# Layer-normalised input through two cross-attentions over one short context

A Trainium2 kernel in raw Bass, and a series of changes to it. Each change is traced through the code, then its result is given.

The kernel is written as one instruction block per engine, and the blocks are ordered against each other only by semaphores. A preparation phase turns and multiplies the weights in numbered jobs: `pe` fills `bank[n % 8]` and raises `job_done`, `act` takes the even jobs and `dve` the odd ones, and `taken` makes `pe` wait for take n - 8 before it reuses a bank. Weights, keys and values are split into a high and a low part, so that three products stand in for one wide product. The main phase walks tiles of 512 positions over two batch entries: normalise, project, score against the context, divide, run the second attention and store. `sp` issues the loads and stores, and `pool` computes the inverse root for the normalisation and some of the low parts.

## The inputs

The reference program's inputs, by name, type and shape:

~~~text
x: float32 [2, 2048, 512]
ctx_1024: float32 [2, 77, 512]
itok_S_0_4092: int32 [2048]
L0_xattn_word_boundaries: int32 [65]
L0_xattn_ln_gamma: float32 [512]
L0_xattn_ln_beta: float32 [512]
L0_xattn_in_proj_w: float32 [1536, 512]
L0_xattn_in_proj_b: float32 [1536]
L0_xattn_out_w: float32 [512, 512]
L0_xattn_out_b: float32 [512]
L1_xattn_Wq: float32 [512, 512]
L1_xattn_bq: float32 [512]
L1_xattn_Wk: float32 [512, 512]
L1_xattn_bk: float32 [512]
L1_xattn_Wv: float32 [512, 512]
L1_xattn_bv: float32 [512]
L1_xattn_Wo: float32 [512, 512]
L1_xattn_bo: float32 [512]
~~~

## The kernel

This version passes the check below. Parts that the changes do not touch are left out, as marked.

~~~python
from contextlib import ExitStack
import concourse.bass as bass
from concourse import mybir
ALU = mybir.AluOpType
ACT = mybir.ActivationFunctionType
AX = mybir.AxisListType
F32 = mybir.dt.float32
F32R = mybir.dt.float32r
F16 = mybir.dt.float16
BF16 = mybir.dt.bfloat16
I32 = mybir.dt.int32
P = 128
EPS = 1e-5
def two_cross_attentions(
    nc: bass.Bass,
    x: bass.AP,
    ctx_in: bass.AP,
    char_bounds: bass.AP,
    word_bounds: bass.AP,
    gamma: bass.AP,
    beta: bass.AP,
    w_in: bass.AP,
# ... lines 23 to 34 left out
):
    B, S, D = x.shape
    J = ctx_in.shape[1]
    H = 16
    DH = D // H
    KT = D // P
    HPT = P // DH
    W = word_bounds.shape[0] - 1
    T = 512
    SUB = T // P
    QT = S // T
    NT = B * QT
    NCB = char_bounds.shape[0]
    CC = NCB // P
    SCALE0 = float(DH) ** -0.5
    SCALE1 = float(D // 8) ** -0.5
    GJ = HPT * J
    BJ = B * J
    NV = 9
    AHEAD = 2
    NPROB = HPT + AHEAD
# ... lines 56 to 58 left out
    with ExitStack() as ctx:
        def sem(name):
            return ctx.enter_context(nc.semaphore(name))
        def keep(name, shape, dt):
            return ctx.enter_context(nc.sbuf_tensor(name, shape, dt))
# ... lines 64 to 87 left out
        banks = ctx.enter_context(nc.psum_tensor("banks", [P, 8, 512], F32))
# ... lines 89 to 98 left out
        with ExitStack() as prep:
            def tmp(name, shape, dt):
                return prep.enter_context(nc.sbuf_tensor(name, shape, dt))
# ... lines 102 to 105 left out
            wk1_sb = w_in_sb[:, KT:2 * KT, :]
            w_out_sb = tmp("w_out_sb", [P, KT, D], F32)
            wq1_sb = tmp("wq1_sb", [P, KT, D], F32)
            wv1_sb = tmp("wv1_sb", [P, KT, D], F32)
            wT1 = tmp("wT1", [P, KT, D], F32)
            vw1 = wT1[0:J + 2, 0:B, :]
            ctx_sb = tmp("ctx_sb", [J, B, D], F32)
            bq1_cols = tmp("bq1_cols", [P, KT], F32)
            kT = tmp("kT", [P, KT, B, J], F32)
            kT_hi = tmp("kT_hi", [P, KT, B, J], F32R)
            kT_lo = tmp("kT_lo", [P, KT, B, J], F32R)
            vwT = kT[:, :, :, :].rearrange("p k b j -> p k (b j)")
            k1T = tmp("k1T", [P, KT, BJ], F32)
            m_f = tmp("m_f", [P, KT, B, J], F32)
            with ExitStack() as early:
                pick = early.enter_context(nc.sbuf_tensor("pick", [P, CC, 2 * W], BF16))
            v1T = tmp("v1T", [P, KT, BJ], F32)
            w2_f = tmp("w2_f", [P, KT, B, J], F32)
            vrows = tmp("vrows", [NV * KT, P], F32)
            gs = tmp("gs", [P, KT], F32)
            cb_i = tmp("cb_i", [CC, P], I32)
            cb_f = tmp("cb_f", [CC, P], F32)
# ... lines 128 to 130 left out
            widx = tmp("widx", [P, 2 * W], F32)
            widx2 = tmp("widx2", [P, 2 * W], F32)
            kcol = tmp("kcol", [P, CC], F32)
            wcol_i = tmp("wcol_i", [W, 4], I32)
            wcol = tmp("wcol", [W, 4], F32)
            ce_cs = tmp("ce_cs", [P, 1], F32)
            act_mark = tmp("act_mark", [P, 1], F32)
            beta_rows = tmp("beta_rows", [P, D], F32)
            p1ones = tmp("p1ones", [P, 2], F32)
            dve_mark = tmp("dve_mark", [P, 1], F32)
            cend = tmp("cend", [W, 1], F32)
            ge = tmp("ge", [W, 3, J], F32)
            rng = tmp("rng", [W, 3, J], F32)
            wT0 = tmp("wT0", [P, KT, D], F32)
            ctxT0 = tmp("ctxT0", [P, KT, BJ], F32)
            v0T = tmp("v0T", [P, KT, BJ], F32)
        with ExitStack() as last_only:
            rd_last = last_only.enter_context(nc.sbuf_tensor("rd_last", [P, 2, T], F32))
# ... lines 149 to 154 left out
        with ExitStack() as heads_only:
            prob = heads_only.enter_context(nc.sbuf_tensor("prob", [J, NPROB, T], F32))
# ... lines 157 to 165 left out
        with ExitStack() as z_only:
            z = z_only.enter_context(nc.sbuf_tensor("z", [P, SUB, D], F32))
# ... lines 168 to 191 left out
        pool_step = sem("pool_step")
        cb_ready = sem("cb_ready")
        gs_ready = sem("gs_ready")
        hi_done = sem("hi_done")
        wo_split = sem("wo_split")
        prep_lo = sem("prep_lo")
        qb_step = sem("qb_step")
        qb_step2 = sem("qb_step2")
        wq_split = sem("wq_split")
        k_split = sem("k_split")
        kdiag_done = sem("kdiag_done")
        v0T_done = sem("v0T_done")
        v0T_ready = sem("v0T_ready")
        v0_done = sem("v0_done")
# ... lines 206 to 252 left out
        def at(t, per, c):
            return t * per + c
        JCTX = 0
        JWK = JCTX + 2
        JV = JWK + KT
        JK = JV + 1
        JWQ = JK + KT
        JWQ1 = JWQ + KT
        JK1 = JWQ1 + KT
        JM = JK1 + KT
        JP = JM + KT
        JV1 = JP + 1
        JWO = JV1 + KT
        JVWT = JWO + KT
        JVW = JVWT + KT
        JW2 = JVW + B
        JCOL = JW2 + KT
        JC = JCOL + 1
        JWV = JC + 1
        NJ = JWV + KT
        assert JV % 2 == 0
        ACT_JOBS = (NJ + 1) // 2
        NCONST = 8 + KT + 2 * B
        SCORE_BANKS = [(0, 1, 7)[h % 3] for h in range(H - HPT)] + [0, 1] * (HPT // 2)
        TURN_BANKS = (7, 7, 0, 1)
        MAX_BANKS = (2, 7, 0, 1)
        V_BQ, V_BK, V_GAMMA, V_BETA, V_BOUT, V_BQ1, V_BK1, V_BV1, V_BV = range(NV)
        def taken(eng, n):
            if n % 2 == 0:
                eng.wait_ge(act_took, n // 2 + 1)
            else:
                eng.wait_ge(dve_took, n // 2 + 1)
        def vcol(v, k):
            return vcols[:, v * KT + k:v * KT + k + 1]
        block = ctx.enter_context(nc.Block())
        @block.sync
        def _(sp):
            w_in_v = w_in.rearrange("(t p) d -> p t d", p=P)
            def rows(dst, src, signal):
                sp.dma_start(dst[:, :, :], src.rearrange("(t p) d -> p t d", p=P)).then_inc(signal, 16)
            sp.dma_start(ctx_sb[:, :, :], ctx_in.rearrange("b j d -> j b d")).then_inc(s_ctx, 16)
            sp.dma_start(w_in_sb[:, KT:2 * KT, :], w_in_v[:, KT:2 * KT, :]).then_inc(s_wk, 16)
            vecs = [b_in[0:D], b_in[D:2 * D], gamma, beta, b_out, bq1, bk1, bv1, b_in[2 * D:3 * D]]
            for n, v in enumerate(vecs):
                sp.dma_start(vrows[n * KT:(n + 1) * KT, :], v.rearrange("(k p) -> k p", p=P)).then_inc(s_vec, 16)
            sp.dma_start(cb_i[:, :], char_bounds.rearrange("(c p) -> c p", p=P)).then_inc(s_vec, 16)
            sp.dma_start(w_in_sb[:, 0:KT, :], w_in_v[:, 0:KT, :]).then_inc(s_wq, 16)
            sp.dma_start(beta_rows[:, :], beta.rearrange("(o d) -> o d", o=1).broadcast_to([P, D])).then_inc(s_wq, 16)
            rows(wq1_sb, wq1, s_w1[0])
            wb = word_bounds.rearrange("(w o) -> w o", o=1)
            with nc.allow_non_contiguous_dma(reason="65 word boundaries, one per partition"):
                for dst, src in (((0, W, 0), (0, W)), ((0, W, 1), (1, W + 1)),
                                 ((0, 1, 2), (0, 1)), ((1, W, 2), (0, W - 1)),
                                 ((0, W - 1, 3), (2, W + 1)), ((W - 1, W, 3), (W, W + 1))):
                    sp.dma_start(wcol_i[dst[0]:dst[1], dst[2]:dst[2] + 1], wb[src[0]:src[1], :]).then_inc(s_word, 16)
            sp.dma_start(wb_i[:, :], word_bounds.rearrange("(o w) -> o w", o=1).broadcast_to([P, W + 1])).then_inc(s_word, 16)
            for sub in range(SUB):
                sp.dma_start(xs[0][:, sub, :], x_t[0, 0, :, sub]).then_inc(x_loaded[0][sub], 16)
            sp.wait_ge(job_done, JWK + KT)
            rows(wk1_sb, wk1, s_w1[1])
            rows(wv1_sb, wv1, s_w1[2])
            rows(w_out_sb, w_out, s_w1[3])
            sp.wait_ge(job_done, JWQ + KT)
            sp.wait_ge(qb_step, KT)
            rows(wo1_sb, wo1, s_w1[4])
            sp.dma_start(w_in_sb[:, 2 * KT:3 * KT, :], w_in_v[:, 2 * KT:3 * KT, :]).then_inc(s_wv, 16)
            sp.wait_ge(k_split, 1)
            for slot, src in enumerate((kT_hi, kT_hi, kT_lo)):
                for a in range(HPT):
                    for b in range(B):
                        sp.dma_start(kstack[DH * slot:DH * (slot + 1), b, a::HPT, :].bitcast(F32),
                                     src[DH * a:DH * (a + 1), :, b, :].bitcast(F32)).then_inc(s_kstack, 16)
            sp.wait_ge(job_done, JM + KT)
            for b in range(B):
                sp.dma_start(vw1[J:J + 1, b, :], bo1.rearrange("(o d) -> o d", o=1)).then_inc(s_bias1, 16)
# ... lines 328 to 330 left out
            def load(t_prev, q, s):
                for sub in range(SUB):
                    sp.wait_ge(x_stored[sub], at(t_prev, 16, 16))
                    sp.dma_start(xs[s][:, sub, :], x_t[s, q, :, sub]).then_inc(x_loaded[s][sub], 16)
# ... lines 335 to 344 left out
            def spread_max(t):
                sp.wait_ge(mrows_ready, at(t, 1, 1))
                for i in range(2):
                    sp.dma_start(qstack[96:P, i * H // 2:(i + 1) * H // 2, :].bitcast(F32),
                                 mrows[:, :].unsqueeze(1).broadcast_to([2 * H, H // 2, T])).then_inc(mrows_spread[i], 16)
            def store(t, q, s):
                for sub in range(SUB):
                    sp.wait_ge(out_ready, at(t, SUB, SUB + sub + 1))
                    sp.dma_start(out_t[s, q, :, sub], xs[s][:, sub, :]).then_inc(x_stored[sub], 16)
            stack(0, halves=2)
            spread_max(0)
            def tile(t, q, s, more=True, loads=True):
                if more:
                    stack(t + 1)
                    spread_max(t + 1)
                store(t, q, s)
                if loads:
                    load(t, q + 1, s)
# ... lines 363 to 370 left out
        def _(pool):
            n = 0
            def link(ins):
                nonlocal n
                n += 1
                ins.then_inc(pool_step, 1)
                pool.wait_ge(pool_step, n)
            consts = 0
            def ready(ins):
                nonlocal consts
                consts += 1
                ins.then_inc(const_ready, 1)
                pool.wait_ge(const_ready, consts)
# ... lines 384 to 407 left out
            def root(t):
                pool.wait_ge(veps_ready, at(t, 1, 1))
                pool.tensor_tensor(rstd[:, :], veps[:, :], mhalf[:, :], ALU.pow).then_inc(rstd_ready, 1)
# ... lines 411 to 414 left out
            with pool.Fori(0, NT - 1) as t:
                root(t + 1)
                for g in range(KT - 1):
                    pool.wait_ge(atthi_ready, at(t, KT, g + 1))
                    pool.tensor_tensor(attT_lo[:, g, :], att[:, g % 2, :], attT_hi[:, g, :],
                                       ALU.subtract).then_inc(attlo_ready, 1)
        @block.tensor
        def _(pe):
            def job(n):
                if n >= 8:
                    taken(pe, n - 8)
                return bank[n % 8]
            def turn_weight(n0, src, row0, k):
                b = job(n0 + k)
                for e in range(KT):
                    last = pe.transpose(b[:, e * P:(e + 1) * P], src[:, row0 + e, k * P:(k + 1) * P], ident[:, :])
                last.then_inc(job_done, 1)
            def product(n, terms, shape):
                b = job(n)
                for i, (l, r) in enumerate(terms):
                    last = pe.matmul(b[0:shape[0], 0:shape[1]], l, r, start=i == 0, stop=i == len(terms) - 1)
                last.then_inc(job_done, 1)
            def mf(k):
                return m_f[:, k, :, :].rearrange("p b j -> p (b j)")
            pe.wait_ge(const_ready, 1)
            pe.wait_ge(s_ctx, 16)
            for n in range(2):
                b = job(JCTX + n)
                for kk in range(2):
                    for bb in range(B):
                        k = 2 * n + kk
                        last = pe.transpose(b[:, kk * BJ + bb * J:kk * BJ + (bb + 1) * J],
                                            ctx_sb[:, bb, k * P:(k + 1) * P], ident[0:J, 0:J])
                last.then_inc(job_done, 1)
            pe.wait_ge(s_wk, 16)
            for k in range(KT):
# ... lines 451 to 454 left out
            pe.transpose(b[:, 0:NV * KT], vrows[:, :], ident[0:NV * KT, 0:NV * KT])
            pe.transpose(b[:, NV * KT:NV * KT + CC], cb_f[:, :], ident[0:CC, 0:CC]).then_inc(job_done, 1)
            for n in (JWK + 3, JWK + 2, JCTX, JCTX + 1):
                taken(pe, n)
            for m in range(KT):
                product(JK + m, [(wT1[:, k, m * P:(m + 1) * P], ctxT0[:, k, :]) for k in range(KT)], (P, BJ))
            pe.wait_ge(s_wq, 32)
            for k in range(KT):
                turn_weight(JWQ, w_in_sb, 0, k)
            pe.wait_ge(s_w1[0], 16)
            for k in range(KT):
                turn_weight(JWQ1, wq1_sb, 0, k)
            pe.wait_ge(s_w1[1], 16)
            for m in range(KT):
                product(JK1 + m, [(wk1_sb[:, k, m * P:(m + 1) * P], ctxT0[:, k, :]) for k in range(KT)], (P, BJ))
            taken(pe, JV)
            taken(pe, JK1 + 3)
            taken(pe, JK1 + 2)
            for m in range(KT):
                product(JM + m, [(wT1[:, k, m * P:(m + 1) * P], k1T[:, k, :]) for k in range(KT)], (P, BJ))
            pe.wait_ge(pick_ready, CC)
            b = job(JP)
            for c in range(CC):
                last = pe.matmul(b[:, 0:1], pick[:, c, :], cb_c[:, c:c + 1], start=c == 0, stop=c == CC - 1)
            last.then_inc(job_done, 1)
            pe.wait_ge(s_w1[2], 16)
            for m in range(KT):
                product(JV1 + m, [(wv1_sb[:, k, m * P:(m + 1) * P], ctxT0[:, k, :]) for k in range(KT)], (P, BJ))
            pe.wait_ge(s_w1[3], 16)
            for k in range(KT):
                turn_weight(JWO, w_out_sb, 0, k)
            taken(pe, JV1 + 3)
            taken(pe, JV1 + 2)
            pe.wait_ge(s_w1[4], 16)
            for m in range(KT):
                product(JVWT + m, [(wo1_sb[:, k, m * P:(m + 1) * P], v1T[:, k, :]) for k in range(KT)], (P, BJ))
            for m in range(KT):
                taken(pe, JVWT + m)
            for bb in range(B):
                b = job(JVW + bb)
                for k in range(KT):
                    last = pe.transpose(b[0:J, k * P:(k + 1) * P], vwT[:, k, bb * J:(bb + 1) * J], ident[:, :])
                last.then_inc(job_done, 1)
            taken(pe, JM + 3)
            taken(pe, JM + 2)
# ... lines 500 to 505 left out
            for bb in range(B):
                for k in range(KT):
                    pe.matmul(b[0:J, bb:bb + 1], m_f[:, k, bb, :], vcol(V_BOUT, k), start=k == 0, stop=False)
                for k in range(KT):
                    last = pe.matmul(b[0:J, bb:bb + 1], k1T[:, k, bb * J:(bb + 1) * J], bq1_cols[:, k:k + 1],
                                     start=False, stop=k == KT - 1)
            last.then_inc(job_done, 1)
            pe.wait_ge(s_wv, 16)
            for k in range(KT):
                turn_weight(JWV, w_in_sb, 2 * KT, k)
            def turn_z(t, sub, z_part=None):
                pe.wait_ge(z_ready, at(t, SUB, sub + 1))
                if sub == 1:
                    pe.wait_ge(zhi_ready, at(t, SUB, sub))
                    pe.wait_ge(zlo_ready, at(t, SUB, sub))
                b = bank[TURN_BANKS[sub]]
                for k in range(KT):
                    last = pe.transpose(b[:, k * P:(k + 1) * P], (z[:, sub] if z_part is None else z_part)[:, k * P:(k + 1) * P], ident[:, :])
                last.then_inc(z_turned, 1)
            def split3(o, lhs, rhs, ks, more=0):
                n, total = 0, 3 * len(ks) + more
                for k in ks:
                    for l, r in ((0, 0), (0, 1), (1, 0)):
                        last = pe.matmul(o, lhs(l, k), rhs(r, k), start=n == 0, stop=n == total - 1)
                        n += 1
                return last
# ... lines 532 to 539 left out
            def project_q(t, s, t_prev=None):
                pe.wait_ge(zlo_ready, at(t, SUB, SUB))
                pe.wait_ge(zhi_ready, at(t, SUB, SUB))
                for m in range(KT):
                    if m == 2 and t_prev is not None:
                        pe.wait_ge(rd_ready, at(t_prev, 1, 1))
                    if m == 3:
                        pe.wait_ge(qlo_ready, at(t, KT, 1))
                        pe.wait_ge(qhi_ready, at(t, KT, 1))
                    split3(bank[m % 3][:, :], lambda l, k: wq[l][:, k, m * P:(m + 1) * P],
                           lambda r, k: zt[r][:, k, :], range(KT)).then_inc(q_done, 1)
                pe.wait_ge(qlo_ready, at(t, KT, 2))
                pe.wait_ge(qhi_ready, at(t, KT, 2))
                split3(bank[1][0:J, :], lambda l, k: mm[l][:, k, s, :],
                       lambda r, k: zt[r][:, k, :], range(KT)).then_inc(s1z_done, 1)
# ... lines 555 to 567 left out
            def turn_max(t):
                pe.wait_ge(mx_ready, at(t, 1, 1))
                for sub in range(SUB):
                    last = pe.transpose(bank[1][0:2 * H, sub * P:(sub + 1) * P], mx2[:, sub, :], ident[:, :])
                last.then_inc(mx_turned, 1)
# ... lines 573 to 599 left out
            def second_scores(t, s):
                pe.wait_ge(max_taken, at(t + 1, SUB * KT, SUB * KT - 3))
                pe.wait_ge(attlo_ready, at(t, KT, KT))
                pe.wait_ge(atthi_ready, at(t, KT, KT))
                split3(bank[2][0:J, :], lambda l, k: w2[l][:, k, s, :],
                       lambda r, k: aT[r][:, k, :], range(KT)).then_inc(s1a_done, 1)
            def turn_second(t, s, more):
# ... lines 607 to 612 left out
                for sub in range(SUB):
                    last = pe.transpose(bank[0][:, sub * J:(sub + 1) * J], s1t[0:J, sub * P:(sub + 1) * P],
                                        ident[0:J, 0:J])
                last.then_inc(s1_turned, 1)
            def second_part(t, s, k):
                pe.wait_ge(attlo_ready, at(t, KT, k + 1))
                pe.wait_ge(atthi_ready, at(t, KT, k + 1))
                for l, r in ((0, 0), (0, 1), (1, 0)):
                    last = pe.matmul(bank[7][0:J, :], w2[l][:, k, s, :], aT[r][:, k, :],
                                     start=k == 0 and l + r == 0, stop=k == KT - 1 and l == 1)
                if k == KT - 1:
                    last.then_inc(s1a_done, 1)
            def out_part(t, sub, ks):
                for k in ks:
                    for l, r in ((0, 0), (0, 1), (1, 0)):
                        pe.matmul(bank[3 + sub][:, :], aT[l][:, k, sub * P:(sub + 1) * P], wo[r][:, k, :],
                                  start=k == 0 and l + r == 0, stop=False)
            def out_proj(t, sub):
                out_part(t, sub, range(KT))
            def turn_p1(t):
                pe.wait_ge(p1_ready, at(t, 1, 1))
                for sub in range(SUB):
                    last = pe.transpose(bank[7][0:J + 2, sub * P:(sub + 1) * P], p1[:, sub, :], ident[:, :])
                last.then_inc(p1_turned, 1)
            def second_out(t, s, sub):
                pe.wait_ge(p1Thi_ready, at(t, 1, 1))
                pe.wait_ge(p1Tlo_ready, at(t, 1, 1))
                part = slice(sub * P, (sub + 1) * P)
                pe.matmul(bank[3 + sub][:, :], p1T_hi[:, part], vw1_hi[:, s, :], start=False, stop=False)
                pe.matmul(bank[3 + sub][:, :], p1T_hi[:, part], vw1_lo[:, s, :], start=False, stop=False)
                pe.matmul(bank[3 + sub][:, :], p1T_lo[:, part], vw1_hi[:, s, :],
                          start=False, stop=True).then_inc(out_done, 1)
            def v0_transposed(m):
                for k in range(KT):
                    last = pe.matmul(bank[3 + m][:, 0:BJ], wT0[:, k, m * P:(m + 1) * P], ctxT0[:, k, :],
                                     start=k == 0, stop=k == KT - 1)
                last.then_inc(v0T_done, 1)
            taken(pe, NJ - 1 - (NJ - 1 - 7) % 8)
            turn_z(0, 0, att[:, 0])
            for n in range(NJ - 8, NJ):
                taken(pe, n)
            v0_transposed(0)
            turn_z(0, 1, att[:, 1])
            turn_z(0, 2, att[:, 0])
            turn_z(0, 3, att[:, 1])
            v0_transposed(1)
            pe.wait_ge(act_prepared, 1)
            pe.wait_ge(dve_prepared, 1)
            project_q(0, 0)
            max_scores(0, 0)
            v0_transposed(2)
            turn_max(0)
            v0_transposed(3)
            pe.wait_ge(v0T_ready, KT)
            for bb in range(B):
                for k in range(KT):
                    last = pe.transpose(bank[3 + bb][0:J, k * P:(k + 1) * P], v0T[:, k, bb * J:(bb + 1) * J],
                                        ident[:, :])
                last.then_inc(v0_done, 1)
            pe.wait_ge(v0_ready, B)
            pe.wait_ge(const_ready, NCONST)
# ... lines 674 to 730 left out
        def takes(n):
            b = bank[n % 8]
            for j0, dst in ((JWQ, wT0), (JWK, wT1), (JWV, wT0), (JWO, wT0), (JWQ1, wT1)):
                if j0 <= n < j0 + KT:
                    return dst[:, n - j0, :], b[:, :], None, None
            if JCTX <= n < JCTX + 2:
                k = 2 * (n - JCTX)
                return ctxT0[:, k:k + 2, :].rearrange("p k j -> p (k j)"), b[:, 0:2 * BJ], None, None
            if JVW <= n < JVW + B:
                return vw1[0:J, n - JVW, :], b[0:J, :], None, None
            for j0, dst, v, f in ((JK, kT, V_BK, None), (JK1, k1T, V_BK1, None), (JV1, v1T, V_BV1, None),
                                  (JM, m_f, None, SCALE1), (JW2, w2_f, None, None), (JVWT, vwT, None, None)):
                if j0 <= n < j0 + KT:
                    d = dst[:, n - j0]
                    if len(d.shape) == 3:
                        d = d.rearrange("p b j -> p (b j)")
                    return d, b[:, 0:BJ], None if v is None else vcol(v, n - j0), f
            if n == JCOL:
                return colm[:, :, :].rearrange("p b j -> p (b j)"), b[:, 0:BJ], None, None
            if n == JC:
                return c_col[:, :], b[0:J, 0:B], None, None
            if n == JP:
                return ce_cs[:, :], b[:, 0:1], None, None
        @block.scalar
        def _(act):
            def take(n):
                act.wait_ge(job_done, n + 1)
                if n == JV:
                    b = bank[JV % 8]
                    act.activation(cb_c[:, :], b[:, NV * KT:NV * KT + CC], ACT.Copy).then_inc(cb_ready, 1)
                    act.activation(vcols[:, :], b[:, 0:NV * KT], ACT.Copy).then_inc(act_took, 1)
                    return
                dst, src, bias, factor = takes(n)
                if bias is not None:
                    taken(act, JV)
                    act.activation(dst, src, ACT.Identity, bias=bias).then_inc(act_took, 1)
                else:
                    act.activation(dst, src, ACT.Copy, scale=1.0 if factor is None else factor)\
                       .then_inc(act_took, 1)
            def take_all(j0, j1):
                for n in range(j0 + j0 % 2, j1, 2):
                    take(n)
            take_all(JCTX, JWQ)
            for n in range(JK, JK + KT):
                taken(act, n)
            act.activation(kT_hi[:, :, :, :], kT[:, :, :, :], ACT.Copy).then_inc(hi_done, 1)
            take_all(JWQ, JWQ1)
            act.wait_ge(gs_ready, 1)
            for k in range(KT):
                taken(act, JWQ + k)
                act.activation(wqT_hi[:, k, :], wT0[:, k, :], ACT.Copy, scale=gs[:, k:k + 1]).then_inc(hi_done, 1)
            take_all(JWQ1, JK1)
            act.wait_ge(const_ready, 4)
            act.wait_ge(hi_done, 1)
            for b in range(B):
                for a in range(HPT):
                    rows = slice(DH * a, DH * (a + 1))
                    act.activation(kdiag_hi[rows, b, :, a * J:(a + 1) * J], kT_hi[rows, :, b, :], ACT.Copy)\
                       .then_inc(kdiag_done, 1)
            take_all(JK1, JP)
            for n in range(JM, JM + KT):
                taken(act, n)
            act.activation(m_hi[:, :, :, :], m_f[:, :, :, :], ACT.Copy).then_inc(hi_done, 1)
            take_all(JP, JWO)
            act.wait_ge(wq_split, KT)
            take_all(JWO, JVWT)
            act.wait_ge(k_split, 1)
            take_all(JVWT, JVW)
            for k in range(KT):
                taken(act, JWO + k)
                act.activation(woT_hi[:, k, :], wT0[:, k, :], ACT.Copy).then_inc(hi_done, 1)
            take_all(JVW, JW2)
            taken(act, JVW)
            taken(act, JVW + 1)
            act.wait_ge(s_bias1, 16 * 2 * B)
            act.activation(vw1_hi[:, :, :], vw1, ACT.Copy).then_inc(hi_done, 1)
            take_all(JW2, JCOL)
            for n in range(JW2, JW2 + KT):
                taken(act, n)
            act.activation(w2_hi[:, :, :, :], w2_f[:, :, :, :], ACT.Copy).then_inc(hi_done, 1)
            take_all(JCOL, JWV)
            act.wait_ge(wo_split, KT)
            take_all(JWV, NJ)
            act.wait_ge(act_took, ACT_JOBS)
            act.wait_ge(hi_done, 2 * KT + 4)
            act.activation(act_mark[:, :], vcols[:, 0:1], ACT.Copy).then_inc(act_prepared, 1)
            def z_high(t, sub):
                act.wait_ge(z_turned, at(t, SUB, sub + 1))
                act.activation(zT_hi[:, :, sub * P:(sub + 1) * P],
                               bank[TURN_BANKS[sub]][:, :].rearrange("p (k c) -> p k c", k=KT), ACT.Copy).then_inc(zhi_ready, 1)
            def q_high(t, s, before=None):
                for m in range(KT):
                    if before is not None and m >= 2:
                        att_high(before, m - 2)
                    act.wait_ge(q_done, at(t, KT, m + 1))
                    act.activation(q_hi[:, m, :], bank[m % 3][:, :], ACT.Identity,
                                   bias=q_bias[:, m:m + 1]).then_inc(qhi_ready, 1)
                act.wait_ge(s1z_done, at(t, 1, 1))
                act.activation(s1z[:, s, :], bank[1][0:J, :], ACT.Copy).then_inc(s1z_ready, 1)
            def max_rows(t):
                act.wait_ge(mx_turned, at(t, 1, 1))
                act.activation(mrows[:, :], bank[1][0:2 * H, :], ACT.Copy).then_inc(mrows_ready, 1)
            def att_high(t, g):
                act.wait_ge(att_ready, at(t, KT, g + 1))
                act.activation(attT_hi[:, g, :], att[:, g % 2, :], ACT.Copy).then_inc(atthi_ready, 1)
            act.wait_ge(s_kstack, 16 * 3 * HPT * B)
            act.wait_ge(dve_prepared, 1)
# ... lines 838 to 845 left out
            act.wait_ge(v0_done, 1)
            act.activation(v0[:, 0, :], bank[3][0:J, :], ACT.Copy).then_inc(v0_ready, 1)
            def tile(t, s, more=True):
                n, ns = t + 1, 1 - s
# ... lines 850 to 874 left out
                act.wait_ge(p1_turned, at(t, 1, 1))
                act.activation(p1T_hi[:, :], bank[7][0:J + 2, :], ACT.Copy).then_inc(p1Thi_ready, 1)
            with act.Fori(0, QT - 1) as i:
                for s in range(2):
# ... lines 879 to 882 left out
        def _(dve):
            nprep = 0
            def link(ins):
                nonlocal nprep
                nprep += 1
                ins.then_inc(prep_step, 1)
                dve.wait_ge(prep_step, nprep)
            def take(n):
                dve.wait_ge(job_done, n + 1)
                dst, src, bias, factor = takes(n)
                if bias is not None:
                    dve.tensor_scalar(dst, src, bias, None, ALU.add).then_inc(dve_took, 1)
                elif factor is not None:
                    dve.tensor_scalar(dst, src, factor, None, ALU.mult).then_inc(dve_took, 1)
                else:
                    dve.tensor_copy(dst, src).then_inc(dve_took, 1)
            cnt = [0]
            base = [0]
            def count(ins):
                cnt[0] += 1
                ins.then_inc(step, 1)
            def own(ins):
                count(ins)
                dve.wait_ge(step, base[0] + cnt[0])
            def own_all(instructions):
                for ins in instructions[:-1]:
                    count(ins)
                own(instructions[-1])
            def normalise(t, q, s):
                for sub in range(SUB):
                    dve.wait_ge(x_loaded[s][sub], at(q, 16, 16))
                    ins = dve.bn_stats(stats[:, sub, :], xs[s][:, sub, :])
                    if sub < SUB - 1:
                        count(ins)
                own(ins)
                even, odd = stats[:, :, 0:3], stats[:, :, 3:6]
                count(dve.tensor_tensor(mean[s][:, :], even[:, :, 1], odd[:, :, 1], ALU.add))
                count(dve.tensor_tensor(mdiff[:, :], even[:, :, 1], odd[:, :, 1], ALU.subtract))
                own(dve.tensor_tensor(veps[:, :], even[:, :, 2], odd[:, :, 2], ALU.add))
                count(dve.tensor_scalar(mean[s][:, :], mean[s][:, :], 0.5, None, ALU.mult))
                count(dve.tensor_tensor(mdiff[:, :], mdiff[:, :], mdiff[:, :], ALU.mult))
                own(dve.tensor_scalar(veps[:, :], veps[:, :], 1.0 / D, EPS, ALU.mult, ALU.add))
                dve.scalar_tensor_tensor(out=veps[:, :], in0=mdiff[:, :], scalar=0.25, in1=veps[:, :],
                                         op0=ALU.mult, op1=ALU.add).then_inc(veps_ready, 1)
                dve.wait_ge(rstd_ready, at(t, 1, 1))
                own(dve.reciprocal(std[s][:, :], rstd[:, :]))
            def z_part(t, s, sub, dst=None):
                dve.tensor_scalar(z[:, sub, :] if dst is None else dst, xs[s][:, sub, :], mean[s][:, sub:sub + 1], rstd[:, sub:sub + 1],
                                  ALU.subtract, ALU.mult).then_inc(z_ready, 1)
            def z_low(t, sub):
                dve.wait_ge(zhi_ready, at(t, SUB, sub + 1))
                part = slice(sub * P, (sub + 1) * P)
                dve.tensor_tensor(zT_lo[:, :, part], bank[TURN_BANKS[sub]][:, :].rearrange("p (k c) -> p k c", k=KT),
                                  zT_hi[:, :, part], ALU.subtract).then_inc(zlo_ready, 1)
            def q_low(t, m):
                dve.wait_ge(qhi_ready, at(t, KT, m + 1))
                dve.scalar_tensor_tensor(out=q_lo[:, m, :], in0=bank[m % 3][:, :], scalar=q_bias[:, m:m + 1],
                                         in1=q_hi[:, m, :], op0=ALU.add, op1=ALU.subtract).then_inc(qlo_ready, 1)
            def take_max(t, us=range(SUB * KT)):
                for u in us:
                    sub, g = u // KT, u % KT
                    dve.wait_ge(maxs_done, at(t, SUB * KT, u + 1))
                    dve.tensor_reduce(mx[:, sub, g * HPT:(g + 1) * HPT],
                                      bank[MAX_BANKS[u % KT]][:, 0:GJ].rearrange("p (a j) -> p a j", a=HPT), AX.X,
                                      ALU.max).then_inc(max_taken, 1)
            def split_max(t):
                dve.wait_ge(max_taken, at(t, SUB * KT, SUB * KT))
                own(dve.tensor_copy(mx_hr, mx))
                own(dve.tensor_copy(mx2[:, :, 0:H], mx_hr))
                dve.tensor_tensor(mx2[:, :, H:2 * H], mx, mx_hr, ALU.subtract).then_inc(mx_ready, 1)
            def one_hot():
                own(dve.tensor_scalar(begun[:, :], tok[:, :], wlo[:, :], None, ALU.is_ge))
                dve.scalar_tensor_tensor(out=onehot[0:W, :], in0=tok[:, :], scalar=whi[:, :], in1=begun[:, :],
                                         op0=ALU.is_lt, op1=ALU.mult).then_inc(onehot_ready, 1)
            def invert(t):
                dve.wait_ge(group_used, at(t, KT, KT))
                dve.reciprocal(rd[:, :], bank[2][:, :]).then_inc(rd_ready, 1)
            def divide_last(t, g):
# ... lines 961 to 965 left out
                if g >= 2:
                    dve.wait_ge(attlo_ready, at(t, KT, g - 1))
                dve.tensor_tensor(att[:, g % 2, :], bank[3 + g][:, :], rd_last[:, g % 2, :], ALU.mult).then_inc(att_ready, 1)
                if g in (1, 2):
                    att_low(t, g - 1)
            def divide(t, g):
                own(dve.stream_shuffle(att[:, g % 2, :], rd[:, :], [g] * DH))
                dve.tensor_tensor(att[:, g % 2, :], bank[3 + g][:, :], att[:, g % 2, :], ALU.mult).then_inc(att_ready, 1)
            def att_low(t, g):
                dve.wait_ge(atthi_ready, at(t, KT, g + 1))
                dve.tensor_tensor(attT_lo[:, g, :], att[:, g % 2, :], attT_hi[:, g, :],
                                  ALU.subtract).then_inc(attlo_ready, 1)
            def take_all(j0, j1):
                for n in range(j0 + 1 - j0 % 2, j1, 2):
                    take(n)
            def pick_chunks(c0, c1):
                for c in range(c0, c1):
                    dve.tensor_scalar(pick[:, c, :], widx[:, :], kcol[:, c:c + 1], None, ALU.is_equal)\
                       .then_inc(pick_ready, 1)
            take_all(JCTX, JV)
            dve.wait_ge(s_vec, 16 * (NV + 1))
            dve.tensor_scalar(cb_f[:, :], cb_i[:, :], 0, J, ALU.max, ALU.min).then_inc(cb_ready, 1)
            taken(dve, JV)
            dve.tensor_copy(bv_cols[:, :], vcols[:, V_BV * KT:(V_BV + 1) * KT]).then_inc(prep_lo, 1)
            dve.tensor_scalar(gs[:, :], vcols[:, V_GAMMA * KT:(V_GAMMA + 1) * KT], SCALE0, None,
                              ALU.mult).then_inc(gs_ready, 1)
            dve.wait_ge(s_wq, 32)
            for m in range(KT):
                dve.tensor_tensor(att[:, m % 2, :], w_in_sb[:, m, :], beta_rows[:, :], ALU.mult).then_inc(qb_step, 1)
                if m % 2:
                    take(JK + m - JK % 2)
                    dve.wait_ge(qb_step, m + 1)
                    dve.tensor_reduce(q_bias[:, m - 1:m + 1], att[:, :, :], AX.X, ALU.add).then_inc(qb_step2, 1)
                    dve.wait_ge(qb_step2, m // 2 + 1)
            link(dve.tensor_tensor(q_bias[:, :], q_bias[:, :], vcols[:, V_BQ * KT:(V_BQ + 1) * KT], ALU.add))
            link(dve.tensor_scalar(q_bias[:, :], q_bias[:, :], SCALE0, None, ALU.mult))
            dve.wait_ge(hi_done, 1)
            dve.tensor_tensor(kT_lo[:, :, :, :], kT[:, :, :, :], kT_hi[:, :, :, :], ALU.subtract).then_inc(k_split, 1)
            take_all(JWQ, JWQ1)
            dve.wait_ge(gs_ready, 1)
            for k in range(KT):
                dve.wait_ge(hi_done, 2 + k)
                dve.scalar_tensor_tensor(out=wqT_lo[:, k, :], in0=wT0[:, k, :], scalar=gs[:, k:k + 1],
                                         in1=wqT_hi[:, k, :], op0=ALU.mult, op1=ALU.subtract).then_inc(wq_split, 1)
            dve.wait_ge(const_ready, 6)
            dve.wait_ge(s_word, 16 * 7)
            link(dve.tensor_copy(wb32[:, :], wb_i[:, :]))
            dve.tensor_copy(widx[:, 0:W], wb32[:, 0:W])
            link(dve.tensor_scalar(widx[:, W:2 * W], wb32[:, 1:W + 1], 1.0, None, ALU.subtract))
            link(dve.tensor_scalar(widx2[:, :], widx[:, :], 0.0, float(NCB), ALU.is_lt, ALU.mult))
            link(dve.tensor_tensor(widx2[:, :], widx2[:, :], widx[:, :], ALU.add))
            link(dve.tensor_scalar(widx[:, :], widx2[:, :], 0.0, float(NCB - 1), ALU.max, ALU.min))
            take_all(JWQ1, JK1)
            pick_chunks(0, CC // 2)
            take_all(JK1, JM)
            pick_chunks(CC // 2, CC)
            dve.tensor_scalar(bq1_cols[:, :], vcols[:, V_BQ1 * KT:(V_BQ1 + 1) * KT], SCALE1, None, ALU.mult)\
               .then_inc(bq1_ready, 1)
            take_all(JM, JP)
            dve.wait_ge(hi_done, KT + 2)
            dve.tensor_tensor(m_lo[:, :, :, :], m_f[:, :, :, :], m_hi[:, :, :, :], ALU.subtract).then_inc(prep_lo, 1)
            dve.wait_ge(const_ready, 4)
            dve.wait_ge(k_split, 1)
            for b in range(B):
                for a in range(HPT):
                    rows = slice(DH * a, DH * (a + 1))
                    dve.tensor_copy(kdiag_lo[rows, b, :, a * J:(a + 1) * J], kT_lo[rows, :, b, :])\
                       .then_inc(kdiag_done, 1)
            take_all(JP, JWO)
            normalise(0, 0, 0)
            z_part(0, 0, 0, att[:, 0, :])
            z_part(0, 0, 1, att[:, 1, :])
            take_all(JWO, JVW)
            for k in range(KT):
                dve.wait_ge(hi_done, KT + 3 + k)
                dve.tensor_tensor(woT_lo[:, k, :], wT0[:, k, :], woT_hi[:, k, :], ALU.subtract).then_inc(wo_split, 1)
            take_all(JVW, JW2)
            link(dve.tensor_copy(wcol[:, :], wcol_i[:, :]))
            taken(dve, JP)
            link(dve.tensor_copy(cend[:, :], ce_cs[W:2 * W, :]))
            link(dve.tensor_copy(wlo[:, :], wcol[:, 0:1]))
            link(dve.tensor_copy(whi[:, :], wcol[:, 1:2]))
# ... lines 1048 to 1054 left out
            dve.tensor_copy(maskw[0:W, :], rng[:, 0, :]).then_inc(prep_lo, 1)
            dve.wait_ge(hi_done, 2 * KT + 3)
            dve.tensor_tensor(vw1_lo[:, :, :], vw1, vw1_hi[:, :, :], ALU.subtract).then_inc(prep_lo, 1)
            take_all(JW2, JCOL)
            dve.wait_ge(hi_done, 2 * KT + 4)
            dve.tensor_tensor(w2_lo[:, :, :, :], w2_f[:, :, :, :], w2_hi[:, :, :, :], ALU.subtract).then_inc(prep_lo, 1)
            take_all(JCOL, NJ)
            dve.wait_ge(prep_lo, 5)
            dve.wait_ge(kdiag_done, 2 * B * HPT)
            dve.wait_ge(wo_split, KT)
            dve.wait_ge(dve_took, NJ - ACT_JOBS)
            dve.memset(p1ones[:, :], 1.0).then_inc(out_ready, SUB)
            dve.wait_ge(out_ready, SUB)
# ... lines 1068 to 1089 left out
            NSTEP = 2 * (SUB + 6 + 1 + 2 * SUB + 1 + SUB + 2 + KT) + 3
# ... lines 1091 to 1155 left out
_INS = ["x", "ctx_1024", "itok_S_0_4092", "L0_xattn_word_boundaries", "L0_xattn_ln_gamma", "L0_xattn_ln_beta",
# ... lines 1157 to 1159 left out
def kernel(**inputs):
# ... lines 1161 to 1166 left out
    for name in _INS:
        a = _np.ascontiguousarray(inputs[name])
        arrays[f"in_{name}_dram"] = a
        args.append(nc.dram_tensor(f"in_{name}_dram", a.shape, _mybir.dt.from_np(a.dtype), kind="ExternalInput").ap())
    shape = tuple(inputs["x"].shape)
    args.append(nc.dram_tensor("out_0_dram", shape, _mybir.dt.float32, kind="ExternalOutput").ap())
# ... lines 1173 to 1176 left out
~~~

## The check

Each version is built for the chip and then run in the instruction-level simulator with its race detector on. The run must end, and the outputs must be finite and agree with the reference within bounds. A version can fail by a data race (a PSUM bank conflict among them), a semaphore race, a deadlock, NaN or inf, wrong values, a read of memory that it has not written, or a refusal by the build. The simulator fills memory that was never written with NaN and refuses most reads of bytes that still belong to an earlier tile.

## Change 1, to the kernel above

~~~diff
--- before.py
+++ after.py
@@ -109,7 +109,9 @@
             wv1_sb = tmp("wv1_sb", [P, KT, D], F32)
             wT1 = tmp("wT1", [P, KT, D], F32)
             vw1 = wT1[0:J + 2, 0:B, :]
-            ctx_sb = tmp("ctx_sb", [J, B, D], F32)
+            with ExitStack() as early:
+                ctx_sb = early.enter_context(nc.sbuf_tensor("ctx_sb", [J, B, D], F32))
+            pick = tmp("pick", [P, CC, 2 * W], BF16)
             bq1_cols = tmp("bq1_cols", [P, KT], F32)
             kT = tmp("kT", [P, KT, B, J], F32)
             kT_hi = tmp("kT_hi", [P, KT, B, J], F32R)
@@ -117,8 +119,6 @@
             vwT = kT[:, :, :, :].rearrange("p k b j -> p k (b j)")
             k1T = tmp("k1T", [P, KT, BJ], F32)
             m_f = tmp("m_f", [P, KT, B, J], F32)
-            with ExitStack() as early:
-                pick = early.enter_context(nc.sbuf_tensor("pick", [P, CC, 2 * W], BF16))
             v1T = tmp("v1T", [P, KT, BJ], F32)
             w2_f = tmp("w2_f", [P, KT, B, J], F32)
             vrows = tmp("vrows", [NV * KT, P], F32)
@@ -260,9 +260,9 @@
         JWQ1 = JWQ + KT
         JK1 = JWQ1 + KT
         JM = JK1 + KT
-        JP = JM + KT
-        JV1 = JP + 1
-        JWO = JV1 + KT
+        JV1 = JM + KT
+        JP = JV1 + KT
+        JWO = JP + 1
         JVWT = JWO + KT
         JVW = JVWT + KT
         JW2 = JVW + B
@@ -306,10 +306,10 @@
                                  ((0, W - 1, 3), (2, W + 1)), ((W - 1, W, 3), (W, W + 1))):
                     sp.dma_start(wcol_i[dst[0]:dst[1], dst[2]:dst[2] + 1], wb[src[0]:src[1], :]).then_inc(s_word, 16)
             sp.dma_start(wb_i[:, :], word_bounds.rearrange("(o w) -> o w", o=1).broadcast_to([P, W + 1])).then_inc(s_word, 16)
+            sp.wait_ge(job_done, JWK + KT)
+            rows(wk1_sb, wk1, s_w1[1])
             for sub in range(SUB):
                 sp.dma_start(xs[0][:, sub, :], x_t[0, 0, :, sub]).then_inc(x_loaded[0][sub], 16)
-            sp.wait_ge(job_done, JWK + KT)
-            rows(wk1_sb, wk1, s_w1[1])
             rows(wv1_sb, wv1, s_w1[2])
             rows(w_out_sb, w_out, s_w1[3])
             sp.wait_ge(job_done, JWQ + KT)
@@ -472,14 +472,14 @@
             taken(pe, JK1 + 2)
             for m in range(KT):
                 product(JM + m, [(wT1[:, k, m * P:(m + 1) * P], k1T[:, k, :]) for k in range(KT)], (P, BJ))
+            pe.wait_ge(s_w1[2], 16)
+            for m in range(KT):
+                product(JV1 + m, [(wv1_sb[:, k, m * P:(m + 1) * P], ctxT0[:, k, :]) for k in range(KT)], (P, BJ))
             pe.wait_ge(pick_ready, CC)
             b = job(JP)
             for c in range(CC):
                 last = pe.matmul(b[:, 0:1], pick[:, c, :], cb_c[:, c:c + 1], start=c == 0, stop=c == CC - 1)
             last.then_inc(job_done, 1)
-            pe.wait_ge(s_w1[2], 16)
-            for m in range(KT):
-                product(JV1 + m, [(wv1_sb[:, k, m * P:(m + 1) * P], ctxT0[:, k, :]) for k in range(KT)], (P, BJ))
             pe.wait_ge(s_w1[3], 16)
             for k in range(KT):
                 turn_weight(JWO, w_out_sb, 0, k)
@@ -787,11 +787,11 @@
                     rows = slice(DH * a, DH * (a + 1))
                     act.activation(kdiag_hi[rows, b, :, a * J:(a + 1) * J], kT_hi[rows, :, b, :], ACT.Copy)\
                        .then_inc(kdiag_done, 1)
-            take_all(JK1, JP)
+            take_all(JK1, JV1)
             for n in range(JM, JM + KT):
                 taken(act, n)
             act.activation(m_hi[:, :, :, :], m_f[:, :, :, :], ACT.Copy).then_inc(hi_done, 1)
-            take_all(JP, JWO)
+            take_all(JV1, JWO)
             act.wait_ge(wq_split, KT)
             take_all(JWO, JVWT)
             act.wait_ge(k_split, 1)
@@ -1002,6 +1002,7 @@
             dve.wait_ge(hi_done, 1)
             dve.tensor_tensor(kT_lo[:, :, :, :], kT[:, :, :, :], kT_hi[:, :, :, :], ALU.subtract).then_inc(k_split, 1)
             take_all(JWQ, JWQ1)
+            take_all(JWQ1, JM)
             dve.wait_ge(gs_ready, 1)
             for k in range(KT):
                 dve.wait_ge(hi_done, 2 + k)
@@ -1015,15 +1016,16 @@
             link(dve.tensor_scalar(widx2[:, :], widx[:, :], 0.0, float(NCB), ALU.is_lt, ALU.mult))
             link(dve.tensor_tensor(widx2[:, :], widx2[:, :], widx[:, :], ALU.add))
             link(dve.tensor_scalar(widx[:, :], widx2[:, :], 0.0, float(NCB - 1), ALU.max, ALU.min))
-            take_all(JWQ1, JK1)
-            pick_chunks(0, CC // 2)
-            take_all(JK1, JM)
-            pick_chunks(CC // 2, CC)
+            pick_chunks(0, CC)
             dve.tensor_scalar(bq1_cols[:, :], vcols[:, V_BQ1 * KT:(V_BQ1 + 1) * KT], SCALE1, None, ALU.mult)\
                .then_inc(bq1_ready, 1)
-            take_all(JM, JP)
+            take_all(JM, JV1)
             dve.wait_ge(hi_done, KT + 2)
             dve.tensor_tensor(m_lo[:, :, :, :], m_f[:, :, :, :], m_hi[:, :, :, :], ALU.subtract).then_inc(prep_lo, 1)
+            take_all(JV1, JWO)
+            normalise(0, 0, 0)
+            z_part(0, 0, 0, att[:, 0, :])
+            z_part(0, 0, 1, att[:, 1, :])
             dve.wait_ge(const_ready, 4)
             dve.wait_ge(k_split, 1)
             for b in range(B):
@@ -1031,10 +1033,6 @@
                     rows = slice(DH * a, DH * (a + 1))
                     dve.tensor_copy(kdiag_lo[rows, b, :, a * J:(a + 1) * J], kT_lo[rows, :, b, :])\
                        .then_inc(kdiag_done, 1)
-            take_all(JP, JWO)
-            normalise(0, 0, 0)
-            z_part(0, 0, 0, att[:, 0, :])
-            z_part(0, 0, 1, att[:, 1, :])
             take_all(JWO, JVW)
             for k in range(KT):
                 dve.wait_ge(hi_done, KT + 3 + k)
~~~

The change places `pick` in the bytes released by `ctx_sb`, moves the `JV1` jobs ahead of `JP`, and reorders loads and `dve` preparation to match. Two things are to be checked: whether every write into bytes released by `ctx_sb` follows the last `JCTX` transpose, and whether `pe`, `act` and `dve` meet the renumbered jobs in an order that lets every `taken` wait be met.

`ctx_sb` holds B * D * 4 = 4,096 bytes per partition and is read by `pe` in jobs 0 and 1. From its start now lie `pick`, `bq1_cols`, then `kT` through `w2_f`, seven tensors of 32 * J bytes. `vrows`, the first that a load fills without a wait, starts at least 256 * CC + 224 * J + 16 bytes on, outside the 4,096 for every J from 18 up. The nearer tensors are written by `act` and `dve`. `dve` opens with job 1, at `job_done` 2; `act` first writes `kT` at `job_done` 9. The Trainium skill's page "TensorE: Matmul & The Clock Gate" has matmuls complete in program order, so both jobs are over.

`JV1` is 27 to 30 and `JP` 31, the order in which `pe` issues them. These need takes 19 to 23: `act` takes 20, 22, and `dve` takes 19, 21, then writes all `CC` chunks, then takes 23. Job 31's `pick_ready` therefore needs no later take. `dve` waits for `hi_done` 6 after takes 23 and 25, the ones `act` needs for `m_hi`. Both engines then ascend through 28, 30 and 27, 29, 31, so every `taken` wait is met.

Verdict: it passes the check.

Result: the version passed the check.

## Change 2, to the kernel above

~~~diff
--- before.py
+++ after.py
@@ -458,7 +458,7 @@
                 taken(pe, n)
             for m in range(KT):
                 product(JK + m, [(wT1[:, k, m * P:(m + 1) * P], ctxT0[:, k, :]) for k in range(KT)], (P, BJ))
-            pe.wait_ge(s_wq, 32)
+            pe.wait_ge(s_wq, 16)
             for k in range(KT):
                 turn_weight(JWQ, w_in_sb, 0, k)
             pe.wait_ge(s_w1[0], 16)
~~~

The change lowers the threshold at which `pe` waits on `s_wq`, before the `JWQ` transposes, from 32 to 16. Two things are to be checked: whether `s_wq` at 16 proves that all of `w_in_sb[:, 0:KT, :]` has landed while the `beta_rows` load increments the same semaphore, and whether `beta_rows` is read only behind a wait that covers both loads.

`sp` starts two loads on `s_wq` with no wait between them: `w_in_sb[:, 0:KT, :]`, then `beta_rows`, each ending in `.then_inc(s_wq, 16)`. Both span 128 partitions. By the Trainium skill's page "DMA: Bandwidth & Descriptors", each then runs on 16 engines, and every engine posts its own +1 when its share has landed. Eight engines that have finished both shares give 8 * 2 = 16 while the other eight still owe their part of `w_in_sb`. `pe.wait_ge(s_wq, 16)` passes on that count, and `turn_weight(JWQ, w_in_sb, 0, k)` transposes all 128 partitions, some of them not landed. A value of 16 does not say which load produced it.

`beta_rows` is read in `dve.tensor_tensor(att[:, m % 2, :], w_in_sb[:, m, :], beta_rows[:, :], ALU.mult)`, behind `dve.wait_ge(s_wq, 32)`. The two loads post 32 in all, so that wait covers both and this read is safe.

The break is the wait on `pe`: a semaphore race on `s_wq`, which on a chip can carry stale weights into `wT0`.

Verdict: it fails with a semaphore race.

Result: the version failed with a semaphore race.

~~~text
SemaphoreRace: PE (I-508) waits for semaphore $103 s_wq >= 16, which can be met by SP (I-64) (incremented it to 16) and also by SP (I-65) (incremented it to 32): on hardware the wait may pass after either.
~~~

## Change 3, on top of change 1

~~~diff
--- before.py
+++ after.py
@@ -195,8 +195,8 @@
         hi_done = sem("hi_done")
         wo_split = sem("wo_split")
         prep_lo = sem("prep_lo")
-        qb_step = sem("qb_step")
-        qb_step2 = sem("qb_step2")
+        qb_product = sem("qb_product")
+        qb_summed = sem("qb_summed")
         wq_split = sem("wq_split")
         k_split = sem("k_split")
         kdiag_done = sem("kdiag_done")
@@ -313,7 +313,7 @@
             rows(wv1_sb, wv1, s_w1[2])
             rows(w_out_sb, w_out, s_w1[3])
             sp.wait_ge(job_done, JWQ + KT)
-            sp.wait_ge(qb_step, KT)
+            sp.wait_ge(qb_product, KT)
             rows(wo1_sb, wo1, s_w1[4])
             sp.dma_start(w_in_sb[:, 2 * KT:3 * KT, :], w_in_v[:, 2 * KT:3 * KT, :]).then_inc(s_wv, 16)
             sp.wait_ge(k_split, 1)
@@ -780,6 +780,11 @@
                 taken(act, JWQ + k)
                 act.activation(wqT_hi[:, k, :], wT0[:, k, :], ACT.Copy, scale=gs[:, k:k + 1]).then_inc(hi_done, 1)
             take_all(JWQ1, JK1)
+            take_all(JK1, JV1)
+            for n in range(JM, JM + KT):
+                taken(act, n)
+            act.activation(m_hi[:, :, :, :], m_f[:, :, :, :], ACT.Copy).then_inc(hi_done, 1)
+            take_all(JV1, JWO)
             act.wait_ge(const_ready, 4)
             act.wait_ge(hi_done, 1)
             for b in range(B):
@@ -787,11 +792,6 @@
                     rows = slice(DH * a, DH * (a + 1))
                     act.activation(kdiag_hi[rows, b, :, a * J:(a + 1) * J], kT_hi[rows, :, b, :], ACT.Copy)\
                        .then_inc(kdiag_done, 1)
-            take_all(JK1, JV1)
-            for n in range(JM, JM + KT):
-                taken(act, n)
-            act.activation(m_hi[:, :, :, :], m_f[:, :, :, :], ACT.Copy).then_inc(hi_done, 1)
-            take_all(JV1, JWO)
             act.wait_ge(wq_split, KT)
             take_all(JWO, JVWT)
             act.wait_ge(k_split, 1)
@@ -991,12 +991,12 @@
                               ALU.mult).then_inc(gs_ready, 1)
             dve.wait_ge(s_wq, 32)
             for m in range(KT):
-                dve.tensor_tensor(att[:, m % 2, :], w_in_sb[:, m, :], beta_rows[:, :], ALU.mult).then_inc(qb_step, 1)
+                dve.tensor_tensor(att[:, m % 2, :], w_in_sb[:, m, :], beta_rows[:, :], ALU.mult).then_inc(qb_product, 1)
                 if m % 2:
                     take(JK + m - JK % 2)
-                    dve.wait_ge(qb_step, m + 1)
-                    dve.tensor_reduce(q_bias[:, m - 1:m + 1], att[:, :, :], AX.X, ALU.add).then_inc(qb_step2, 1)
-                    dve.wait_ge(qb_step2, m // 2 + 1)
+                    dve.wait_ge(qb_product, m + 1)
+                    dve.tensor_reduce(q_bias[:, m - 1:m + 1], att[:, :, :], AX.X, ALU.add).then_inc(qb_summed, 1)
+                    dve.wait_ge(qb_summed, m // 2 + 1)
             link(dve.tensor_tensor(q_bias[:, :], q_bias[:, :], vcols[:, V_BQ * KT:(V_BQ + 1) * KT], ALU.add))
             link(dve.tensor_scalar(q_bias[:, :], q_bias[:, :], SCALE0, None, ALU.mult))
             dve.wait_ge(hi_done, 1)
@@ -1026,6 +1026,10 @@
             normalise(0, 0, 0)
             z_part(0, 0, 0, att[:, 0, :])
             z_part(0, 0, 1, att[:, 1, :])
+            take_all(JWO, JVW)
+            for k in range(KT):
+                dve.wait_ge(hi_done, KT + 3 + k)
+                dve.tensor_tensor(woT_lo[:, k, :], wT0[:, k, :], woT_hi[:, k, :], ALU.subtract).then_inc(wo_split, 1)
             dve.wait_ge(const_ready, 4)
             dve.wait_ge(k_split, 1)
             for b in range(B):
@@ -1033,10 +1037,6 @@
                     rows = slice(DH * a, DH * (a + 1))
                     dve.tensor_copy(kdiag_lo[rows, b, :, a * J:(a + 1) * J], kT_lo[rows, :, b, :])\
                        .then_inc(kdiag_done, 1)
-            take_all(JWO, JVW)
-            for k in range(KT):
-                dve.wait_ge(hi_done, KT + 3 + k)
-                dve.tensor_tensor(woT_lo[:, k, :], wT0[:, k, :], woT_hi[:, k, :], ALU.subtract).then_inc(wo_split, 1)
             take_all(JVW, JW2)
             link(dve.tensor_copy(wcol[:, :], wcol_i[:, :]))
             taken(dve, JP)
~~~

The change renames `qb_step` and `qb_step2` and moves the `kdiag_hi` and `kdiag_lo` copies later, behind other preparation on `act` and `dve`. Two things are to be checked: whether each `dve` take of `JVWT` into `vwT` is ordered after the reads of `kT` for `kT_hi` and `kT_lo`, and whether no wait now ahead of those copies depends on `kdiag_done`.

`vwT` is `kT` in another shape, and `dve` takes jobs 37 and 39 into it, now ahead of `kdiag_lo`. `kT` is read by `act` for `kT_hi`, which raises `hi_done` to 1, and by `dve` for `kT_lo`. `dve.wait_ge(hi_done, 1)` stands ahead of both takes, so the `act` read has ended. `kT_lo` is earlier on the `dve` queue, a strict FIFO by the Trainium skill's page "PSUM — Partial Sum Buffer". Behind it, `link(dve.tensor_copy(wb32[:, :], wb_i[:, :]))` waits for its own completion before take 37. The moved copies read `kT_hi` and `kT_lo`, whose bytes `vwT` does not touch.

`dve.wait_ge(kdiag_done, 2 * B * HPT)` asks for 16, eight from each engine, and follows all of `dve`'s own copies. Ahead of `kdiag_hi`, `act` now waits for takes 23 and 25, which `dve` issues before any `kdiag` work. Ahead of `kdiag_lo`, `dve` waits for `hi_done` 7 to 10 from `woT_hi`. For that `act` needs `wq_split`, `k_split` and takes 33 and 35, all given earlier by `dve`. No wait closes a circle.

Verdict: it passes the check.

Result: the version passed the check.
